# A change to a kernel

A Trainium2 kernel in raw Bass. Each change is traced through the code before it is run; then its result is given, and at the end why.

## The inputs

From the reference program:

~~~python
kernel_name = 'mk_vit_tower_cls_d2_tok_img256_r4_68784e'
~~~

The reference program's inputs, by name, type and shape:

~~~text
x: float32 [128, 1, 96, 96]
cls_tok: float32 [1, 1, 64]
L0_tok_W: float32 [7, 64]
L0_tok_b: float32 [64]
L0_attn_base_phases: float32 [2048, 64]
L0_attn_Wk1: float32 [64, 64]
L0_attn_bk1: float32 [64]
L0_attn_Wk2: float32 [64, 32]
L0_attn_bk2: float32 [32]
L0_attn_Wq1: float32 [64, 64]
L0_attn_bq1: float32 [64]
L0_attn_Wq2: float32 [64, 32]
L0_attn_bq2: float32 [32]
L0_attn_Wvc: float32 [64, 64]
L0_attn_bvc: float32 [64]
L0_attn_Wvp: float32 [64, 64]
L0_attn_bvp: float32 [64]
L0_attn_Wg1: float32 [64, 16]
L0_attn_bg1: float32 [16]
L0_attn_Wg2: float32 [16, 2]
L0_attn_bg2: float32 [2]
L0_attn_ln_g: float32 [64]
L0_attn_ln_b: float32 [64]
L0_attn_Wo: float32 [64, 64]
L0_attn_bo: float32 [64]
L0_ffn_Wg: float32 [8, 64]
L0_ffn_bg: float32 [8]
L0_ffn_W1: float32 [8, 256, 64]
L0_ffn_b1: float32 [8, 256]
L0_ffn_W2: float32 [8, 64, 256]
L0_ffn_b2: float32 [8, 64]
L1_attn_nu_log: float32 [64]
L1_attn_theta_log: float32 [64]
L1_attn_gamma_log: float32 [64]
L1_attn_B_re: float32 [64, 64]
L1_attn_B_im: float32 [64, 64]
L1_attn_C_re: float32 [64, 64]
L1_attn_C_im: float32 [64, 64]
L1_ffn_ln1_w: float32 [64]
L1_ffn_ln2_w: float32 [64]
L1_ffn_wq: float32 [64, 64]
L1_ffn_wk: float32 [32, 64]
L1_ffn_wv: float32 [32, 64]
L1_ffn_wo: float32 [64, 64]
L1_ffn_router_w: float32 [8, 64]
L1_ffn_w1: float32 [8, 170, 64]
L1_ffn_w2: float32 [8, 64, 170]
L1_ffn_w3: float32 [8, 170, 64]
~~~

## The kernel

This version passes the check below. Parts that the changes do not touch are left out, as marked.

~~~python
import numpy as np
import concourse.bass as bass
from concourse import mybir
from contextlib import ExitStack
F32 = mybir.dt.float32
F32R = mybir.dt.float32r
ALU = mybir.AluOpType
ACT = mybir.ActivationFunctionType
AX = mybir.AxisListType
B = 128
D = 64
L = 65
T = 5
NT = L // T
TOK = T * B
HALF = TOK // 2
E = 8
# ... lines 18 to 25 left out
def need(eng, sem, value):
    if not isinstance(value, int) or value > 0:
        eng.wait_ge(sem, value)
# ... lines 29 to 32 left out
        self.nc, self.ctx, self.phase, self.mine = nc, ctx, phase, []
        ctx.callback(self.hand_back)
    def sb(self, name, shape, dt=F32):
        return self.ctx.enter_context(self.nc.sbuf_tensor(f"{self.phase}_{name}", shape, dt))
    def ps(self, name, rows, cols):
        banks = -(-cols // 512)
        return self.ctx.enter_context(self.nc.psum_tensor(f"{self.phase}_{name}", [rows, banks * 512], F32))
    def sems(self, names):
        new = [self.nc.alloc_semaphore(f"{self.phase}_{n}") for n in names.split()]
        self.mine += new
        return new
# ... lines 44 to 48 left out
        self.eng, self.sem, self.total, self.k, self.i, self.per = eng, sem, 0, 0, 0, 0
    def enter(self, i, per):
        self.i, self.per, self.k = i, per, 0
    def leave(self, steps):
        assert self.k == self.per, (self.k, self.per)
        self.total, self.i, self.k, self.per = self.total + steps * self.per, 0, 0, 0
    def leave_straight(self):
        assert not self.per
        self.total, self.k = self.total + self.k, 0
    def link(self, ins):
        ins.then_inc(self.sem, 1)
        self.k += 1
        self.eng.wait_ge(self.sem, self.i * self.per + (self.total + self.k))
# ... lines 62 to 64 left out
        mine = self.i * self.per + (self.total + self.k)
        yield
        self.eng.wait_ge(self.sem, mine)
def norm_statistics(dve, chain, src, cen, sq, stats, rstd_asked, eps=EPS_LN):
    mean, var = stats[:, 0, :], stats[:, 1, :]
    chain.link(dve.tensor_reduce(mean, src, axis=AX.X, op=ALU.add))
# ... lines 71 to 73 left out
    chain.link(dve.tensor_reduce(var, sq, axis=AX.X, op=ALU.add))
# ... lines 75 to 90 left out
EARLY = dict(rowsT=32, ident=B, tokW=512, tokb=512, cls=D, wkq1=128, wkq2=128, bkq2=1, wg1=16, wg2=32, bg2=2, bo0=D, wvc=D,
             wvp=128, phase=L, wo0=128, lng=1, lnb=1, stack2=D, quarter=1, half_pi=1,
             feat_sign=1, sin_scale=1, sin_bias=1, causal0=L, pos_norm=L, descend=T * E)
MIDDLE = dict(up0=CH0 * SPLIT, down0=2 * E * D, gate0=E, gbias0=E, b1=CH0, b2=E // 2)
LATE = dict(up1=2 * CH1 * SPLIT, down1=2 * E * D, gate1=E, ln1=1, ln2=1,
            bN=D, gam=1, nu=1, theta=1, cT=D, c_sign=1, rotJ=128,
            wqx=128, wkx=128, fold=128, ropeq=L, ropek=L, wv=32, wvh=128, wo1=D, mask1=L)
def columns(widths):
    out, at = {}, 0
    for name, w in widths.items():
        out[name] = slice(at, at + w)
        at += w
    return out, at
def tokenizer(nc, x, dram_early, dram_middle, dram_late, early, middle, late, h, minus_half, nT, late_in):
# ... lines 105 to 108 left out
    ec, _ = columns(EARLY)
    with ExitStack() as ctx:
        def sb(name, shape, dt=F32):
            return ctx.enter_context(nc.sbuf_tensor(name, shape, dt))
        def sem(name):
            return ctx.enter_context(nc.semaphore(name))
        images = [sb(f"images{n}", [IMG, GROUP, IMG]) for n in range(GROUPS)]
        filtered = [sb(f"filtered{k}", [128, QUADS, IMG]) for k in range(2)]
        Y = sb("rows_done", [IMG, NR, B])
        Z = sb("maps", [128, GRID * B])
        psF = [ctx.enter_context(nc.psum_tensor(f"ps_rows{k}", [128, 512], F32)) for k in range(2)]
        psT = [ctx.enter_context(nc.psum_tensor(f"ps_turned{k}", [IMG, QUADS, 128], F32)) for k in range(2)]
# ... lines 121 to 124 left out
        rows_mm, rows_out, turned, turned_out = (sem(n) for n in ("rows_mm", "rows_out", "turned", "turned_out"))
# ... lines 126 to 131 left out
            def _(sp):
                sp.dma_start(early[:, first], dram_early[:, first]).then_inc(rows_in, 16)
                for n in range(GROUPS):
                    sp.dma_start(images[n][:, :, :], x[:, n * GROUP:(n + 1) * GROUP, :]).then_inc(x_in[n], 16)
                sp.dma_start(early[:, rest], dram_early[:, rest]).then_inc(early_in, 16)
            @block.gpsimd
            def _(pool):
                pool.memset(minus_half[:, :], -0.5).then_inc(half_set, 1)
                pool.wait_ge(half_set, 1)
                pool.memset(nT[D:, :], 1.0).then_inc(ones, 1)
                pool.wait_ge(early_in, 16)
                pool.dma_start(middle[:, :], dram_middle).then_inc(late_in, 16)
                pool.dma_start(late[:, :], dram_late).then_inc(late_in, 16)
# ... lines 145 to 154 left out
                def turn(n):
                    pe.wait_ge(rows_out, n + 1)
                    need(pe, turned_out, n - 1)
                    for b in range(QUADS):
                        last = pe.transpose(psT[n % 2][:, b, :], filtered[n % 2][:, b, :], early[:, ec["ident"]])
                    last.then_inc(turned, 1)
# ... lines 161 to 182 left out
            def _(act):
                for n in range(GROUPS):
                    act.wait_ge(rows_mm, n + 1)
                    need(act, turned, n - 1)
                    act.copy(filtered[n % 2][:, :, :].rearrange("p b c -> p (b c)"),
                             psF[n % 2][:, 0:QUADS * IMG]).then_inc(rows_out, 1)
                for half in range(2):
                    act.wait_ge(cols_mm, half + 1)
                    act.copy(Z[:, half * 512:(half + 1) * 512], psZ[:, half * 512:(half + 1) * 512]).then_inc(cols_out, 1)
            @block.vector
            def _(dve):
                for n in range(GROUPS):
                    dve.wait_ge(turned, n + 1)
                    into = Y[:, :, n * GROUP:(n + 1) * GROUP].rearrange("c r (q b) -> c r q b", q=QUADS)
                    dve.tensor_copy(into, psT[n % 2][:, :, :].rearrange("c b (q r) -> c r q b", r=NR)).then_inc(turned_out, 1)
                dve.wait_ge(early_in, 16)
                dve.tensor_copy(h[:, 0, :], early[:, ec["cls"]]).then_inc(cls_out, 1)
                for i in range(GRID):
                    dve.wait_ge(tok_mm, i + 1)
                    dve.tensor_tensor(h[:, 1 + GRID * i:1 + GRID * (i + 1), :].rearrange("p j d -> p (j d)"),
                                      psH[i % 2][:, :], early[:, ec["tokb"]], ALU.add).then_inc(tok_out, 1)
def tiles(t, g):
    return t[:, bass.ds(g * TOK, TOK)]
def pieces():
    return [(0, 512), (512, TOK - 512)]
def attention0(nc, early, h, n_all, minus_half, nT, late_in):
    c, _ = columns(EARLY)
    with ExitStack() as ctx:
        sb = Room(nc, ctx, "attention0").sb
# ... lines 212 to 219 left out
def project0(nc, early, c, h, minus_half, nT, phi, gate_diff):
    NG = 16
    with ExitStack() as ctx:
        room = Room(nc, ctx, "project0")
        sb, ps = room.sb, room.ps
# ... lines 225 to 230 left out
        psT, psA, psB, psG = ps("psT", D, TOK), ps("psA", 128, TOK), ps("psB", 128, TOK), ps("psG", B, T * NG)
# ... lines 232 to 240 left out
            def _(pool):
                def add_norm(g):
                    pool.wait_ge(n_set, g + 1)
                    pool.tensor_tensor(moved[:, :, :], n_tile[g % 2][:, :, :],
                                       early[:, c["bo0"]].unsqueeze(1).to_broadcast([B, T, D]), ALU.add).then_inc(moved_set, 1)
                    pool.wait_ge(moved_set, g + 1)
                    tile = h[:, g * T:(g + 1) * T, :]
                    pool.tensor_tensor(tile, tile, moved[:, :, :], ALU.add).then_inc(added, 1)
                    pool.wait_ge(added, g + 1)
                pool.memset(first[:, 0:1], 0.0).then_inc(first_set, 1)
                for g in range(NT):
                    rstd_step(pool, stats[g % 3], minus_half, rstd_asked, rstd, g + 1)
                    if g >= 2:
                        add_norm(g - 2)
                add_norm(NT - 2)
                add_norm(NT - 1)
# ... lines 257 to 350 left out
                        last = pe.transpose(psT[:, t * B:(t + 1) * B], n_tile[g % 2][:, t, :], early[:, c["ident"]])
# ... lines 352 to 387 left out
    for part in two_pi:
# ... lines 389 to 394 left out
        room = Room(nc, ctx, "content0")
        sb, ps = room.sb, room.ps
# ... lines 397 to 407 left out
        def batches(t, i, rows=slice(0, 64)):
# ... lines 409 to 411 left out
            def _(pool):
                pool.memset(kf[64:, :, :], 0.0).then_inc(c_blank, 1)
                pool.memset(qf[64:, :, :], 0.0).then_inc(c_blank, 1)
                pool.memset(val[64:, :, :], 0.0).then_inc(c_blank, 1)
                pool.memset(score[64:, :, :], 0.0).then_inc(c_blank, 1)
# ... lines 417 to 509 left out
def combine0(nc, early, c, h, nT, content, gates, cs, cs_diag, late_in):
    W = 8
    TILES = [(0, 1)] + [(1 + W * k, W) for k in range((L - 1) // W)]
    N = len(TILES)
    with ExitStack() as ctx:
        room = Room(nc, ctx, "combine0")
        sb, ps = room.sb, room.ps
# ... lines 517 to 521 left out
        halves = sb("halves", [B, W])
        psP = ps("psP", 128, W * B)
        psC, psQ, psW = ([ps(f"{name}{k}", B, W * D) for k in range(n)] for name, n in (("psC", 1), ("psQ", 2), ("psW", 1)))
        psN = ps("psN", 128, W // 2 * B)
        psC, psQ, psW = ([x[:, :].rearrange("b (t d) -> b t d", d=D) for x in y] for y in (psC, psQ, psW))
# ... lines 527 to 530 left out
        ident = early[:, c["ident"]]
        def over(x, n):
            return x[:, 0:n].unsqueeze(2).to_broadcast([B, n, D])
        with nc.Block() as block:
            @block.gpsimd
            def _(pool):
                pool.memset(halves[:, :], -0.5).then_inc(half_set, 1)
                pool.wait_ge(half_set, 1)
                for g, (t0, n) in enumerate(TILES):
                    pool.wait_ge(rstd_asked, g + 1)
                    pool.tensor_tensor(stats[g % 2][:, 2, 0:n], stats[g % 2][:, 1, 0:n], halves[:, 0:n], ALU.pow).then_inc(rstd, 1)
                pool.wait_ge(late_in, 32)
            @block.vector
            def _(dve):
                chain = Chain(dve, step)
                def sums(g):
# ... lines 547 to 550 left out
                    for k in range(n):
# ... lines 552 to 554 left out
                        else:
                            ins = dve.scalar_tensor_tensor(z[g % 2][:, k, :], values, turn, before, ALU.mult, ALU.add)
# ... lines 557 to 640 left out
            def _(pe):
# ... lines 642 to 663 left out
                def turn(g):
                    n = TILES[g][1]
                    pe.wait_ge(normed_set, g + 1)
                    need(pe, NT_set, g)
                    if n == 1:
                        last = pe.transpose(psN[0:D, 0:B], normed[g % 2][:, 0, :], ident)
                    else:
                        for k in range(n // 2):
                            last = pe.transpose(psN[:, k * B:(k + 1) * B],
                                                normed[g % 2][:, 2 * k:2 * k + 2, :].rearrange("b t d -> b (t d)"), ident)
                    last.then_inc(N_mm, 1)
# ... lines 675 to 703 left out
    for at, (values, place, top) in enumerate(((val, first, m1), (left, second, m2))):
        over = lambda x: x.unsqueeze(2).to_broadcast([B, T, E])
        yield from chain.spread(dve.tensor_reduce(top, values, axis=AX.X, op=ALU.max))
        yield from chain.spread(dve.tensor_tensor(eq, values, over(top), ALU.is_equal))
        yield from chain.spread(dve.tensor_tensor(ranked, eq, descend, ALU.mult))
        yield from chain.spread(dve.tensor_reduce(best, ranked, axis=AX.X, op=ALU.max))
# ... lines 710 to 713 left out
def over_bodies(eng, body, chain=None, per=0):
# ... lines 715 to 719 left out
    if chain is not None:
        chain.leave(1)
    for g in range(1, NT - 1):
# ... lines 723 to 729 stand in the diff
    PAIRS = E // 2
    KINDS = 1 + layer
    chunks = CHUNKS0 if layer == 0 else CHUNKS1
    units = [(p, half, chunk) for p in range(PAIRS) for half in range(2) for chunk in chunks[p]]
# ... lines 734 to 736 left out
    col_of, piece_ends, at = {}, [], 0
    for p in range(PAIRS):
        for kind in range(KINDS):
# ... lines 740 to 765 left out
    with ExitStack() as ctx:
        room = Room(nc, ctx, f"moe{layer}")
        sb, ps = room.sb, room.ps
        w_hi, w_lo = sb("w_hi", [128, NUP], F32R), sb("w_lo", [128, NUP], F32R)
        w_gate = sb("w_gate", [128, 2 * E], F32R)
        nTr = [sb(f"nT_parts{k}", [128, TOK], F32R) for k in range(2)]
        nrm, split = sb("nrm", [B, T, D]), sb("split", [B, T, 128])
        cen, sq, stats = sb("cen", [B, T, D]), sb("sq", [B, T, D]), sb("stats", [B, 3, T])
        hid = [sb(f"hid{k}", [128, HALF]) for k in range(NHID)]
# ... lines 775 to 780 stand in the diff
        tiny = {k: sb("r_" + k, [B, T]) for k in "m0 m1 m2 best diff ex den rec w2 sum".split()}
        psU = [ps(f"psU{k}", 128, HALF) for k in range(4 if layer == 0 else 5)]
        psY = ps("psY", 128, 1024)[:, :].rearrange("p (x n) -> p x n", x=2)[:, :, 0:HALF]
# ... lines 784 to 798 stand in the diff
            else:
                need(eng, hid_act, g * ACT_PER + (act_upto[u] - (ACT_PER if u < 0 else 0)))
        def wait_ring(eng, g, u):
# ... lines 802 to 821 stand in the diff
            @block.gpsimd
            def _(pool):
# ... lines 824 to 856 stand in the diff
                scale = late[:, c["ln2"]] if layer == 1 else 1.0
                begin = 0
                for end in piece_ends:
                    cols = slice(up_cols.start + begin, up_cols.start + end)
                    act.activation(w_hi[:, begin:end], late[:, cols], ACT.Copy, scale=scale).then_inc(w_hi_set, 1)
                    begin = end
                act.activation(w_gate[:, 0:E], late[:, gate_cols], ACT.Copy, scale=scale).then_inc(w_hi_set, 1)
                def high_parts(g):
                    act.wait_ge(n_set, g + 1)
                    need(act, T_mm, g * len(TURNS))
                    act.copy(split[:, :, 0:D].bitcast(F32R), nrm[:, :, :]).then_inc(hi_set, 1)
                def keep_transposed(g, slot, part):
                    t0, t1 = TURNS[part]
# ... lines 870 to 875 stand in the diff
                        act.activation(tiny["ex"][:, :], tiny["diff"][:, :], ACT.Exp).then_inc(exp_set, 1)
                    else:
                        act.activation(small["prob"][:, :, :], small["d"][:, :, :], ACT.Tanh, scale=0.5).then_inc(exp_set, 1)
# ... lines 879 to 885 stand in the diff
                    else:
                        ins = act.copy(dst, psY)
                    ins.then_inc(y_out, 1)
                def evict(g, u):
                    if layer == 1:
                        act.wait_ge(up_mm, g * UPG + (u + 1))
                        bank = gate_bank[u]
                        before = [v for v in range(u) if gate_bank[v] == bank]
                        wait_evicted(act, g, before[-1] if before else max(v for v in range(UPG) if gate_bank[v] == bank) - UPG)
# ... lines 895 to 900 left out
                                       bias=late[:, c["b1"]][:, k:k + 1]).then_inc(hid_act, 1)
# ... lines 902 to 907 stand in the diff
                            if p > 0:
                                read_y(g, slot, p - 1)
                            elif before:
                                read_y(g - 1, 1 - slot, PAIRS - 1)
# ... lines 912 to 926 left out
            def _(dve):
                chain = Chain(dve, step)
                def norm(g):
# ... lines 930 to 938 left out
                    dve.tensor_scalar(var, var, 1.0 / D, EPS_LN if layer == 0 else EPS_RMS, ALU.mult, ALU.add).then_inc(rstd_asked, 1)
# ... lines 940 to 969 left out
                def end_routing(g):
                    dst = weights[:, bass.ds(g * T, T), :]
                    if layer == 0:
# ... lines 973 to 978 left out
                        dve.tensor_tensor(dst, S["first"], S["second"], ALU.add).then_inc(routed, 1)
                    else:
# ... lines 981 to 996 left out
                        yield from chain.spread(dve.tensor_reduce(V["w2"], S["first"], axis=AX.X, op=ALU.add))
                        yield from chain.spread(dve.scalar_tensor_tensor(V["den"], V["sum"], 1e-9, V["w2"], ALU.mult, ALU.add))
                        yield from chain.spread(dve.reciprocal(V["rec"], V["den"]))
                        dve.tensor_tensor(dst, S["first"], over(V["rec"]), ALU.mult).then_inc(routed, 1)
# ... lines 1001 to 1014 stand in the diff
                        dve.wait_ge(gate_mm, g * UPG + (u + 1))
# ... lines 1016 to 1024 left out
                def body(g, slot, before, front):
                    work = {"a": ask_routing(g), "e": end_routing(g)}
                    if front:
# ... lines 1028 to 1037 stand in the diff
                    for left in work.values():
                        for _ in left:
                            pass
                chain.enter(0, NORM_STEPS)
# ... lines 1042 to 1044 left out
                begin = 0
                for n, end in enumerate(piece_ends + [NUP + E]):
# ... lines 1047 to 1057 left out
                    begin = end
                for _ in first:
                    pass
                chain.leave(1)
                over_bodies(dve, body, chain, NORM_STEPS + ASK_STEPS + END_STEPS)
# ... lines 1063 to 1068 stand in the diff
            def _(pe):
                def transposes(g, part):
                    t0, t1 = TURNS[part]
# ... lines 1072 to 1078 stand in the diff
                        last = pe.transpose(psM[:, (t - t0) * B:(t - t0 + 1) * B], split[:, t, :], ident)
# ... lines 1080 to 1086 stand in the diff
                    last.then_inc(L_mm, 1)
                def up(g, slot, u, first_tile=False):
                    p, half, chunk = units[u]
                    moving = nTr[slot][:, half * HALF:(half + 1) * HALF]
                    if u == 0 or layer == 1 and half == 1 and units[u - 1][1] == 0:
                        pe.wait_ge(nTr_set, g * len(TURNS) + (half + 1 if layer == 1 else 1))
# ... lines 1093 to 1100 left out
                    for psum, kind, done in turns:
                        if kind == 1:
                            before = [v for v in range(u) if gate_bank[v] == gate_bank[u]]
                            wait_evicted(pe, g, before[-1] if before else
# ... lines 1105 to 1109 left out
                def down(g, p):
# ... lines 1111 to 1113 left out
                    if layer == 0:
                        wait_evicted(pe, g, max(u for u in range(last_unit) if on_dve[u] != on_dve[last_unit]))
                    w = late[:, down_cols].rearrange("p (n d) -> p n d", d=D)
                    for half, side, u, block_at, start, stop in downs(p):
# ... lines 1118 to 1127 stand in the diff
                    last.then_inc(out_mm, 1)
                def body(g, slot, before, front):
                    for p, k, u in places():
                        up(g, slot, u, not before)
# ... lines 1132 to 1137 left out
                        if k == DOWN:
                            if p > 0:
# ... lines 1140 to 1151 stand in the diff
                            transposes(g + 1, 1)
                for part in range(len(TURNS)):
                    transposes(0, part)
# ... lines 1155 to 1160 stand in the diff
    c, ec = columns(LATE)[0], columns(EARLY)[0]
    W = 2 * D
    with ExitStack() as ctx:
        room = Room(nc, ctx, "recur")
        sb, ps = room.sb, room.ps
        ex, theta, gam = sb("ex", [128, 1]), sb("theta", [128, 1]), sb("gam", [128, 1])
        ang, turns, trig, mod = sb("ang", [128, 2 * T]), sb("turns", [128, T]), sb("trig", [128, 2, T]), sb("mod", [128, T])
        part, lam = [sb(f"part{k}", [128, W]) for k in range(2)], sb("lambda", [128, T, W])
        in_w, out_w = sb("in_w", [128, D]), sb("out_w", [128, (T + 1) * D])
        into, through, last_through = sb("into", [128, 3 * W]), sb("through", [128, T * D]), sb("last_through", [128, D])
        n_tile, nT = [sb(f"n_tile{k}", [B, T, D]) for k in range(2)], [sb(f"nT{k}", [128, 3, B]) for k in range(2)]
# ... lines 1172 to 1176 left out
        (step, exps, ang_set, trig_set, tg_set, part_set, lam_set, in_set, out_mm, out_set, into_mm, into_set, through_mm,
         through_set, zeros, cen_set, sq_set, rstd_asked, rstd, n_set, T_mm, nT_set, S_mm, s_set, Y_mm, added) = room.sems(
            "step exps ang_set trig_set tg_set part_set lam_set in_set out_mm out_set into_mm into_set through_mm "
            "through_set zeros cen_set sq_set rstd_asked rstd n_set T_mm nT_set S_mm s_set Y_mm added")
        ident = early[:, ec["ident"]]
        powers = early[:, ec["descend"]][:, E - T:E]
        with nc.Block() as block:
            @block.gpsimd
            def _(pool):
                pool.memset(into[0:D, 2 * W:], 0.0).then_inc(zeros, 1)
                pool.memset(last_through[0:D, :], 0.0).then_inc(zeros, 1)
                pool.wait_ge(zeros, 2)
                pool.memset(through[D:, 0:D], 0.0).then_inc(zeros, 1)
                pool.wait_ge(zeros, 3)
                for g in range(NT):
                    rstd_step(pool, stats[g % 3], minus_half, rstd_asked, rstd, g + 1)
# ... lines 1193 to 1354 left out
def attention1(nc, late, early, h, x, minus_half):
    with ExitStack() as ctx:
        sb = Room(nc, ctx, "attention1").sb
        nT, qx, kx = sb("nT", [128, L * B]), sb("queries", [128, L * B]), sb("keys", [128, L * B])
# ... lines 1359 to 1365 stand in the diff
        room = Room(nc, ctx, "project1")
        sb, ps = room.sb, room.ps
        cen, stats = [sb(f"cen{k}", [B, T, D]) for k in range(3)], [sb(f"stats{k}", [B, 5, T]) for k in range(3)]
        sq, halves = sb("sq", [B, T, D]), sb("halves", [B, 2 * T])
        n_tile, k_parts = [sb(f"n_tile{k}", [B, T, D]) for k in range(2)], [sb(f"k_parts{k}", [128, TOK]) for k in range(2)]
        psT, psQ, psK, psF = ps("psT", 128, TOK), ps("psQ", 128, TOK), ps("psK", 128, TOK), ps("psF", 128, TOK)
        (step, half_set, cen_set, sq_set, factors_asked, factors, x_set, n_set, T_mm, nT_set, Q_mm, q_set, K_mm, k_parts_set,
         F_mm, k_set, V_mm, side_set, blank) = room.sems(
# ... lines 1374 to 1376 left out
        def at(t, g):
            return t[:, g * TOK:(g + 1) * TOK]
        with nc.Block() as block:
            @block.gpsimd
            def _(pool):
                pool.memset(halves[:, :], -0.5).then_inc(half_set, 1)
                pool.wait_ge(half_set, 1)
                for g in range(NT):
                    pool.memset(nT[D:, g * TOK:(g + 1) * TOK], 0.0).then_inc(blank, 1)
                    pool.wait_ge(blank, g + 1)
                    pool.wait_ge(factors_asked, 2 * g + 2)
                    two = stats[g % 3][:, 3:5, :].rearrange("b x t -> b (x t)")
                    pool.tensor_tensor(two, stats[g % 3][:, 1:3, :].rearrange("b x t -> b (x t)"), halves[:, :],
                                       ALU.pow).then_inc(factors, 1)
                    pool.wait_ge(factors, g + 1)
            @block.vector
            def _(dve):
# ... lines 1394 to 1400 left out
                def variance(g):
                    total, var, both = stats[g % 3][:, 0, :], stats[g % 3][:, 1, :], stats[g % 3][:, 2, :]
# ... lines 1403 to 1477 left out
                        last = pe.transpose(psT[0:D, t * B:(t + 1) * B], n_tile[g % 2][:, t, :], early[:, ec["ident"]])
# ... lines 1479 to 1511 left out
def heads1(nc, late, early, nT, qx, kx, sides):
    c, ec = columns(LATE)[0], columns(EARLY)[0]
    BF16 = mybir.dt.bfloat16
    HL = NH * L
    TQ = L - 1
    QUAD = 4
    NQ = B // QUAD
    PER = BG // QUAD
    with ExitStack() as ctx:
        room = Room(nc, ctx, "heads1")
        sb, ps = room.sb, room.ps
# ... lines 1523 to 1526 left out
        top, total, inv = ([sb(f"{name}{k}", [128, 2 * NH]) for k in range(2)] for name in ("top", "total", "inv"))
# ... lines 1528 to 1539 left out
        with nc.Block() as block:
            @block.gpsimd
            def _(pool):
                def keys(i):
                    need(pool, S_mm, (i - 1) * PER)
                    for hd in range(NH):
                        rows = slice(32 * hd, 32 * hd + 32)
                        ins = pool.tensor_copy(kb[i % 2][rows, :, hd, :].rearrange("p b t -> p t b"),
                                               by_token(kx)[rows, :, i * BG:(i + 1) * BG])
                    ins.then_inc(kb_set, 1)
                    pool.wait_ge(kb_set, i + 1)
                for i in range(NBG):
                    if i < 2:
                        pool.memset(kb[i][:, :, :, :], 0.0).then_inc(zeroed, 1)
                        pool.wait_ge(zeroed, i + 1)
                    keys(i)
# ... lines 1556 to 1570 left out
                def turn(q):
                    pe.wait_ge(prob_set, q + 1)
                    need(pe, pT_set, q * 2)
                    for pair in range(2):
                        for hd in range(NH):
                            last = pe.transpose(psP[:, pair, hd * 128:(hd + 1) * 128], prob[q % 3][:, pair * NH + hd, :],
                                                early[:, ec["ident"]])
                        last.then_inc(P_mm, 1)
# ... lines 1579 to 1612 left out
                dve.tensor_copy(unit[:, :], early[:, ec["ident"]][:, 0:TQ]).then_inc(consts, 1)
# ... lines 1614 to 1640 left out
            def _(act):
# ... lines 1642 to 1649 left out
                def keep_turned(q):
                    need(act, O_mm, q - 1)
                    for pair in range(2):
                        act.wait_ge(P_mm, q * 2 + (pair + 1))
                        act.copy(probT[q % 2][0:L, pair, :, :].rearrange("s h t -> s (h t)"), psP[:, pair, :]).then_inc(pT_set, 1)
                def keep_outputs(q):
                    act.wait_ge(O_mm, q + 1)
                    into = nT[:, :].rearrange("p (t b) -> p b t", b=B)[:, q * QUAD:(q + 1) * QUAD, 1:]
                    act.copy(into, psO[:, 0:QUAD * TQ].rearrange("p (b t) -> p b t", t=TQ)).then_inc(y_set, 1)
                act.wait_ge(consts, 6)
                for q in range(NQ + 4):
# ... lines 1661 to 1664 left out
                    if q < NQ:
                        exponential(q)
                        if q % PER == 0:
# ... lines 1668 to 1701 stand in the diff
            return ctx.enter_context(nc.sbuf_tensor(name, shape, dt))
        early = sb("early", [128, columns(EARLY)[1]])
        late = sb("late", [128, columns(LATE)[1]])
        h = sb("h", [B, L, D])
# ... lines 1706 to 1724 stand in the diff
    w = np.maximum(0.0, 1.0 - np.abs(at[:, None] - np.arange(n)[None, :]) / scale)
    return w / w.sum(axis=1, keepdims=True)
# ... lines 1727 to 1733 left out
def shape_constants():
# ... lines 1735 to 1737 left out
    rows = np.concatenate([m2 @ lo2 @ lo1, m2 @ hi2 @ lo1, m1 @ lo1, m1 @ hi1])
# ... lines 1739 to 1763 left out
def packed(widths, parts):
    cols, total = columns(widths)
    out = np.zeros((128, total), np.float32)
    for name, at in cols.items():
# ... lines 1768 to 1815 left out
        cols = []
# ... lines 1817 to 1831 left out
        for kind, w in enumerate((f["w1"], f["w3"])):
# ... lines 1833 to 1850 left out
~~~

## The check

Each version is built for the chip and then run in the instruction-level simulator with its race detector on. The run must end, and the outputs must be finite and agree with the reference within bounds. A version can fail by a data race, a semaphore race, a deadlock, NaN or inf, wrong values, a read of memory that it has not written, or a refusal by the build. The simulator fills memory that was never written with NaN and refuses most reads of bytes that still belong to an earlier tile.

## Change 1, to the kernel above

~~~diff
--- before.py
+++ after.py
@@ -723,7 +723,7 @@
         counted(0, 1, lambda: body(g, g % 2, True, True))
         if chain is not None:
             chain.leave(1)
-def moe(nc, layer, late, early, src, resid, out, minus_half):
+def moe(nc, layer, late, early, src, resid, out, minus_half, scratch):
     c, ec = columns(LATE if layer else MIDDLE)[0], columns(EARLY)[0]
     up_cols, down_cols, gate_cols = (c[f"{k}{layer}"] for k in ("up", "down", "gate"))
     NUP = up_cols.stop - up_cols.start
@@ -775,6 +775,8 @@
         sil = [sb(f"silu{k}", [128, HALF]) for k in range(3)] if layer else None
         y = [sb(f"y{k}", [128, PAIRS, TOK]) for k in range(2)]
         scaled = sb("scaled", [B, T, E * D])
+        weightsT, wide = sb("weightsT", [T * E, B]), sb("wide", [128, PAIRS, TOK])
+        total, both = [sb(f"total{k}", [128, TOK]) for k in range(2)], sb("both", [B, T, D])
         sum4, sum2, sum1 = sb("sum4", [B, T, 4 * D]), sb("sum2", [B, T, 2 * D]), sb("sum1", [B, T, D])
         weights = sb("weights", [B, L, E])
         small = {k: sb("r_" + k, [B, T, E]) for k in "val eq ranked left first second d prob".split()}
@@ -784,15 +786,18 @@
         MBANKS = 2 - layer
         psM = ps("psM", 128, MBANKS * 512)
         LOGITS_AT = TOK if layer == 0 else 128
+        WT_AT = 768 if layer == 0 else 256
+        weights_ps = psM[0:T * E, WT_AT:WT_AT + B]
         logits_ps = psM[:, LOGITS_AT:LOGITS_AT + 2 * T * E].rearrange("b (t x e) -> b t e x", x=2, e=E)
         (step, w_hi_set, w_lo_set, rstd_asked, rstd, n_set, hi_set, lo_set, T_mm, nTr_set, L_mm,
          L_read, exp_asked, exp_set, routed, up_mm, gate_mm, hid_act, hid_dve, down_mm, y_out, out_mm, scaled_set,
-         summed, added, stored, pool_step, act_taken) = room.sems(
+         summed, added, stored, pool_step, act_taken, wT_set, wT_out, wide_in, total_set, back_mm, back_read) = room.sems(
             "step w_hi_set w_lo_set rstd_asked rstd n_set hi_set lo_set T_mm nTr_set L_mm "
             "L_read exp_asked exp_set routed up_mm gate_mm hid_act hid_dve down_mm y_out out_mm scaled_set "
-            "summed added stored pool_step act_taken")
+            "summed added stored pool_step act_taken wT_set wT_out wide_in total_set back_mm back_read")
         ident = early[:, ec["ident"]]
         TURNS = [(0, T)] if layer == 0 else [(0, 4), (4, T)]
+        PARTS = len(TURNS)
         def wait_evicted(eng, g, u):
             if on_dve[u]:
                 need(eng, hid_dve, g * DVE_PER + (dve_upto[u] - (DVE_PER if u < 0 else 0)))
@@ -802,20 +807,18 @@
             need(eng, down_mm, g * PAIRS + (units[u][0] - 1))
         if layer == 0:
             LOGITS, DOWN = (0, 2), 4
-            OUTS = [(0, 7), (1, 2), (1, 7), (2, 2), (2, 6)]
+            BACK, READ = [(1, 4)], [(1, 6)]
             TURN = [(3, 2)]
-            WEIGH = [(0, 7), (1, 3), (1, 7), (2, 3), (2, 7)]
-            HI, KEEP, EXP = (1, 5), [(3, 2)], (3, 0)
+            KEEP_W, HI, KEEP, EXP = (0, 6), (1, 5), [(3, 2)], (3, 0)
             NORM_STEPS, ASK_STEPS, END_STEPS = 5, TOP_TWO_LINKS + 1, 5
             SLOTS = {(0, 4): "aannnnnn", (1, 4): "naaaaaa", (2, 4): "naaaaaaa", (3, 4): "eeeeee"}
         else:
-            LOGITS, DOWN = (0, 0), 1
-            OUTS = [(0, 3), (1, 0), (1, 3), (2, 0), (2, 2)]
+            LOGITS, DOWN = (0, 2), 1
+            BACK, READ = [(1, 1), (2, 1)], [(1, 2), (2, 2)]
             TURN = [(3, 1), (3, 3)]
-            WEIGH = OUTS
-            HI, KEEP, EXP = (1, 3), [(3, 1), (3, 3)], (0, 3)
+            KEEP_W, HI, KEEP, EXP = (0, 4), (1, 3), [(3, 1), (3, 3)], (0, 5)
             NORM_STEPS, ASK_STEPS, END_STEPS = 2, 2, 18
-            SLOTS = {(0, 1): "aaaannn", (1, 1): "neeeeee", (2, 1): "neeeeee", (3, 1): "eeeeeee"}
+            SLOTS = {(0, 3): "aaaannn", (1, 1): "neeeeee", (2, 1): "neeeeee", (3, 1): "eeeeeee"}
         def places():
             return [(p, k, first_of[p] + k) for p in range(PAIRS) for k in range(2 * len(chunks[p]))]
         with nc.Block() as block:
@@ -824,33 +827,63 @@
                 chain = Chain(pool, pool_step)
                 def deviation(g):
                     rstd_step(pool, stats, minus_half, rstd_asked, rstd, g + 1)
-                def add_up(g):
+                def add_back(n):
+                    pool.wait_ge(back_read, PARTS * (n + 1))
+                    tile = resid[:, n * T:(n + 1) * T, :]
+                    pool.tensor_tensor(tile, tile, both[:, :, :], ALU.add).then_inc(added, 1)
+                    pool.wait_ge(added, n + 1)
+                def weigh_wide(n):
+                    mine, into = y[n % 2], total[n % 2]
+                    pool.wait_ge(wide_in, 32 * (n + 1))
+                    pool.wait_ge(y_out, PAIRS * (n + 1))
+                    for p in range(PAIRS):
+                        chain.link(pool.tensor_tensor(mine[:, p, :], mine[:, p, :], wide[:, p, :], ALU.mult))
+                        if p == 1:
+                            need(pool, back_mm, PARTS * (n - 1))
+                            chain.link(pool.tensor_tensor(into[:, :], mine[:, 0, :], mine[:, 1, :], ALU.add))
+                        elif p == 2:
+                            chain.link(pool.tensor_tensor(into[:, :], into[:, :], mine[:, 2, :], ALU.add))
+                    pool.tensor_tensor(into[:, :], into[:, :], mine[:, PAIRS - 1, :], ALU.add).then_inc(total_set, 1)
+                def add_last(g):
                     for t in range(T):
-                        pool.wait_ge(scaled_set, g * T + (t + 1))
+                        pool.wait_ge(scaled_set, t + 1)
                         chain.link(pool.tensor_tensor(sum4[:, t, :], scaled[:, t, 0:4 * D], scaled[:, t, 4 * D:8 * D], ALU.add))
-                        pool.sem_inc(summed, 1)
                         chain.link(pool.tensor_tensor(sum2[:, t, :], sum4[:, t, 0:2 * D], sum4[:, t, 2 * D:4 * D], ALU.add))
                         chain.link(pool.tensor_tensor(sum1[:, t, :], sum2[:, t, 0:D], sum2[:, t, D:2 * D], ALU.add))
-                    tile = resid[:, bass.ds(g * T, T), :]
+                    tile = resid[:, g * T:(g + 1) * T, :]
                     pool.tensor_tensor(tile, tile, sum1[:, :, :], ALU.add).then_inc(added, 1)
                     pool.wait_ge(added, g + 1)
                 deviation(0)
-                deviation(1)
-                with pool.Fori(1, NT - 1) as g:
-                    chain.enter(g - 1, 3 * T)
-                    deviation(g + 1)
-                    add_up(g - 1)
-                chain.leave(NT - 2)
-                for g in (NT - 2, NT - 1):
-                    chain.enter(0, 3 * T)
-                    add_up(g)
-                    chain.leave(1)
+                for g in range(NT):
+                    if g < NT - 1:
+                        deviation(g + 1)
+                    if g >= 2:
+                        add_back(g - 2)
+                    if g >= 1:
+                        weigh_wide(g - 1)
+                add_back(NT - 2)
+                add_last(NT - 1)
             @block.sync
             def _(sp):
+                def widen(n):
+                    sp.wait_ge(wT_set, n + 1)
+                    need(sp, wide_in, 32 * n)
+                    sp.dma_start(scratch.rearrange("e t b -> t e b"), weightsT[:, :]).then_inc(wT_out, 16)
+                    sp.wait_ge(wT_out, 16 * (n + 1))
+                    need(sp, total_set, n)
+                    for side in range(2):
+                        rows = scratch.rearrange("(p s) t b -> s p (t b)", s=2)[side:side + 1]
+                        sp.dma_start(wide[D * side:D * side + D, :, :], rows.to_broadcast([D, PAIRS, TOK])).then_inc(wide_in, 16)
+                def store(g):
+                    sp.wait_ge(added, g + 1)
+                    sp.dma_start(out[:, g * T:(g + 1) * T, :], resid[:, g * T:(g + 1) * T, :]).then_inc(stored, 16)
+                for n in range(NT - 1):
+                    widen(n)
+                    if layer == 1 and n >= 1:
+                        store(n - 1)
                 if layer == 1:
-                    with sp.Fori(0, NT) as g:
-                        sp.wait_ge(added, g + 1)
-                        sp.dma_start(out[:, bass.ds(g * T, T), :], resid[:, bass.ds(g * T, T), :]).then_inc(stored, 16)
+                    store(NT - 2)
+                    store(NT - 1)
                     sp.wait_ge(stored, 16 * NT)
             @block.scalar
             def _(act):
@@ -870,6 +903,11 @@
                     act.wait_ge(T_mm, g * len(TURNS) + (part + 1))
                     take_waits(act, act_taken)
                     act.copy(nTr[slot][:, t0 * B:t1 * B], psM[:, 0:(t1 - t0) * B]).then_inc(nTr_set, 1)
+                def keep_weights(n):
+                    act.wait_ge(L_mm, n + 2)
+                    act.wait_ge(L_read, n + 2)
+                    need(act, wT_out, 16 * n)
+                    act.copy(weightsT[:, :], weights_ps).then_inc(wT_set, 1)
                 def exponentials(g):
                     act.wait_ge(exp_asked, g + 1)
                     if layer == 0:
@@ -879,7 +917,7 @@
                 def read_y(g, slot, p):
                     act.wait_ge(down_mm, g * PAIRS + (p + 1))
                     if p == 0:
-                        need(act, out_mm, (g - 1) * T)
+                        need(act, total_set, g - 1)
                     dst = y[slot][:, p, :].rearrange("d (x n) -> d x n", x=2)
                     if layer == 0:
                         ins = act.activation(dst, psY, ACT.Identity, bias=late[:, c["b2"]][:, p:p + 1])
@@ -902,6 +940,8 @@
                 def body(g, slot, before, front):
                     for p, k, u in places():
                         evict(g, u)
+                        if before and (p, k) == KEEP_W:
+                            keep_weights(g - 1)
                         if layer == 1 and front and (p, k) == KEEP[0]:
                             keep_transposed(g + 1, 1 - slot, 0)
                         if k == DOWN:
@@ -1001,14 +1041,19 @@
                     yield
                     dve.wait_ge(routed, g + 1)
                 def weigh(g, t):
-                    dve.wait_ge(out_mm, g * T + (t + 1))
-                    if t == 0:
-                        need(dve, summed, g * T)
+                    dve.wait_ge(out_mm, t + 1)
                     bank = 512 * (t % MBANKS)
                     dve.tensor_tensor(scaled[:, t, :].rearrange("b (e d) -> b e d", e=E),
                                       psM[:, bank:bank + E * D].rearrange("b (e d) -> b e d", e=E),
                                       weights[:, bass.ds(g * T + t, 1), :].squeeze(1).unsqueeze(2).to_broadcast([B, E, D]),
                                       ALU.mult).then_inc(scaled_set, 1)
+                def read_back(n, part):
+                    t0, t1 = TURNS[part]
+                    dve.wait_ge(back_mm, PARTS * n + (part + 1))
+                    if part == 0:
+                        need(dve, added, n)
+                    halves = psM[:, 0:(t1 - t0) * 128].rearrange("b (t s d) -> b t d s", s=2, d=D)
+                    dve.tensor_reduce(both[:, t0:t1, :], halves, axis=AX.X, op=ALU.add).then_inc(back_read, 1)
                 def evict(g, u):
                     if layer == 1:
                         dve.wait_ge(hid_act, g * UPG + (u + 1))
@@ -1028,10 +1073,8 @@
                         work["n"] = norm(g + 1)
                     for p, k, u in places():
                         evict(g, u)
-                        if before:
-                            for t in range(T):
-                                if WEIGH[t] == (p, k):
-                                    weigh(g - 1, t)
+                        if g >= 2 and (p, k) in READ:
+                            read_back(g - 2, READ.index((p, k)))
                         for kind in SLOTS.get((p, k), ""):
                             if kind in work:
                                 next(work[kind], None)
@@ -1063,6 +1106,8 @@
                 chain.enter(0, ASK_STEPS + END_STEPS)
                 body(NT - 1, 0, True, False)
                 chain.leave(1)
+                for part in range(PARTS):
+                    read_back(NT - 2, part)
                 for t in range(T):
                     weigh(NT - 1, t)
             @block.tensor
@@ -1072,7 +1117,8 @@
                     pe.wait_ge(lo_set, g + 1)
                     need(pe, L_read, g)
                     if part == 0:
-                        need(pe, scaled_set, (g - 1) * T)
+                        need(pe, back_read, PARTS * (g - 2))
+                        need(pe, wT_set, g - 1)
                     else:
                         pe.wait_ge(nTr_set, g * len(TURNS) + part)
                     for t in range(t0, t1):
@@ -1080,7 +1126,9 @@
                     last.then_inc(T_mm, 1)
                 def logits(g, slot):
                     pe.wait_ge(nTr_set, (g + 1) * len(TURNS))
-                    need(pe, scaled_set, (g - 1) * T)
+                    if g >= 1:
+                        pe.wait_ge(routed, g)
+                        pe.transpose(weights_ps, weights[:, (g - 1) * T:g * T, :].rearrange("b t e -> b (t e)"), ident)
                     for t in range(T):
                         at = LOGITS_AT + t * 2 * E
                         last = pe.matmul(psM[:, at:at + 2 * E], nTr[slot][:, t * B:(t + 1) * B], w_gate[:, :], start=True, stop=True)
@@ -1118,10 +1166,22 @@
                         last = pe.matmul(psY[64 * side:64 * side + 64, half, :], w[:, block_at, :], hid[hid_of[u]][:, :],
                                          start=start, stop=stop)
                     last.then_inc(down_mm, 1)
+                def back(n, part):
+                    t0, t1 = TURNS[part]
+                    if part == 0:
+                        pe.wait_ge(total_set, n + 1)
+                        pe.wait_ge(L_read, min(n + 3, NT))
+                        pe.wait_ge(wT_set, min(n + 2, NT - 1))
+                    else:
+                        pe.wait_ge(back_read, PARTS * n + part)
+                    for t in range(t0, t1):
+                        last = pe.transpose(psM[:, (t - t0) * 128:(t - t0 + 1) * 128], total[n % 2][:, t * B:(t + 1) * B], ident)
+                    last.then_inc(back_mm, 1)
                 def token_major(g, slot, t):
                     if t == 0:
                         pe.wait_ge(y_out, (g + 1) * PAIRS)
-                    need(pe, scaled_set, g * T + max(t + 1 - MBANKS, 0))
+                        pe.wait_ge(back_read, PARTS * (NT - 1))
+                    need(pe, scaled_set, max(t + 1 - MBANKS, 0))
                     for p in range(PAIRS):
                         at = 512 * (t % MBANKS) + p * 128
                         last = pe.transpose(psM[:, at:at + 128], y[slot][:, p, t * B:(t + 1) * B], ident)
@@ -1140,12 +1200,8 @@
                                 down(g, p - 1)
                             elif before:
                                 down(g - 1, PAIRS - 1)
-                        if before:
-                            for t in range(T):
-                                if OUTS[t] == (p, k):
-                                    if t == 0:
-                                        pe.wait_ge(L_read, g + 1)
-                                    token_major(g - 1, 1 - slot, t)
+                        if g >= 2 and (p, k) in BACK:
+                            back(g - 2, BACK.index((p, k)))
                         if layer == 0 and front and (p, k) == TURN[0]:
                             transposes(g + 1, 0)
                         if layer == 1 and front and (p, k) == TURN[1]:
@@ -1155,6 +1211,8 @@
                 over_bodies(pe, body)
                 body(NT - 1, 0, True, False)
                 down(NT - 1, PAIRS - 1)
+                for part in range(PARTS):
+                    back(NT - 2, part)
                 for t in range(T):
                     token_major(NT - 1, 0, t)
 def recurrence(nc, late, early, h, minus_half):
@@ -1359,7 +1417,7 @@
         sides = sb("values_side", [128, B // 4, L])
         project1(nc, late, early, h, x, minus_half, nT, qx, kx, sides)
         heads1(nc, late, early, nT, qx, kx, sides)
-        output1(nc, late, h, x, nT)
+        output1(nc, late, early, h, x, nT)
 def project1(nc, late, early, h, x, minus_half, nT, qx, kx, sides):
     c, ec = columns(LATE)[0], columns(EARLY)[0]
     with ExitStack() as ctx:
@@ -1668,34 +1726,61 @@
                             keep_values(q // PER)
                 act.wait_ge(first_mm, 1)
                 act.copy(nT[:, 0:B], psO[:, 0:B]).then_inc(first_set, 1)
-def output1(nc, late, h, x, yT):
-    c, _ = columns(LATE)
+def output1(nc, late, early, h, x, yT):
+    c, ec = columns(LATE)[0], columns(EARLY)[0]
+    PAIRS = [(2 * k, 2 if 2 * k + 1 < NT else 1) for k in range((NT + 1) // 2)]
+    NPAIR = len(PAIRS)
     with ExitStack() as ctx:
         room = Room(nc, ctx, "output1")
-        psW = [room.ps(f"psW{k}", B, T * D) for k in range(4)]
-        W_mm, x_set, h_set = room.sems("W_mm x_set h_set")
-        def flat(a, g):
-            return a[:, g * T:(g + 1) * T, :].rearrange("b t d -> b (t d)")
+        sides = [room.sb(f"sides{k}", [128, TOK]) for k in range(2)]
+        psA, psB = ([room.ps(f"{name}{k}", 128, TOK) for k in range(2)] for name in ("psA", "psB"))
+        A_mm, sides_set, B_mm, x_set, h_set = room.sems("A_mm sides_set B_mm x_set h_set")
+        ident = early[:, ec["ident"]]
         with nc.Block() as block:
             @block.tensor
             def _(pe):
-                for g in range(NT):
-                    need(pe, x_set, g - 3)
+                def project(k):
+                    g, n = PAIRS[k]
+                    need(pe, sides_set, k - 1)
+                    for begin, cols in pieces():
+                        for s in range(n):
+                            at = (g + s) * TOK + begin
+                            last = pe.matmul(psA[k % 2][D * s:D * s + D, begin:begin + cols], late[:, c["wo1"]],
+                                             yT[:, at:at + cols], start=True, stop=True)
+                    last.then_inc(A_mm, 1)
+                def turn(k):
+                    rows = D * PAIRS[k][1]
+                    pe.wait_ge(sides_set, k + 1)
+                    need(pe, x_set, k - 1)
                     for t in range(T):
-                        at = (g * T + t) * B
-                        last = pe.matmul(psW[g % 4][:, t * D:(t + 1) * D], yT[:, at:at + B], late[:, c["wo1"]],
-                                         start=True, stop=True)
-                    last.then_inc(W_mm, 1)
+                        last = pe.transpose(psB[k % 2][:, t * 128:t * 128 + rows], sides[k % 2][0:rows, t * B:(t + 1) * B],
+                                            ident[0:rows, 0:rows])
+                    last.then_inc(B_mm, 1)
+                project(0)
+                for k in range(1, NPAIR):
+                    project(k)
+                    turn(k - 1)
+                turn(NPAIR - 1)
+            @block.scalar
+            def _(act):
+                for k in range(NPAIR):
+                    rows = D * PAIRS[k][1]
+                    act.wait_ge(A_mm, k + 1)
+                    need(act, B_mm, k - 1)
+                    act.copy(sides[k % 2][0:rows, :], psA[k % 2][0:rows, 0:TOK]).then_inc(sides_set, 1)
             @block.vector
             def _(dve):
-                for g in range(NT):
-                    dve.wait_ge(W_mm, g + 1)
-                    dve.tensor_tensor(flat(x, g), flat(x, g), psW[g % 4][:, 0:T * D], ALU.add).then_inc(x_set, 1)
-                    if g > 0:
-                        dve.wait_ge(x_set, g)
-                        dve.tensor_tensor(flat(h, g - 1), flat(h, g - 1), flat(x, g - 1), ALU.add).then_inc(h_set, 1)
-                dve.wait_ge(x_set, NT)
-                dve.tensor_tensor(flat(h, NT - 1), flat(h, NT - 1), flat(x, NT - 1), ALU.add).then_inc(h_set, 1)
+                for k, (g, n) in enumerate(PAIRS):
+                    tile = x[:, g * T:(g + n) * T, :].rearrange("b (s t) d -> b t s d", t=T)
+                    turned = psB[k % 2][:, 0:T * 128].rearrange("b (t s d) -> b t s d", s=2, d=D)[:, :, 0:n, :]
+                    dve.wait_ge(B_mm, k + 1)
+                    dve.tensor_tensor(tile, tile, turned, ALU.add).then_inc(x_set, 1)
+            @block.gpsimd
+            def _(pool):
+                for k, (g, n) in enumerate(PAIRS):
+                    tile = slice(g * T, (g + n) * T)
+                    pool.wait_ge(x_set, k + 1)
+                    pool.tensor_tensor(h[:, tile, :], h[:, tile, :], x[:, tile, :], ALU.add).then_inc(h_set, 1)
 def program(nc, x, early_d, middle_d, late_d, out, phases=99):
     with ExitStack() as ctx:
         def sb(name, shape, dt=F32):
@@ -1706,19 +1791,20 @@
         n_all = sb("n_all", [B, L, D])
         minus_half = sb("minus_half", [B, T])
         late_in = ctx.enter_context(nc.semaphore("late_in"))
+        scratch = nc.dram_tensor("routing_weights", (E, T, B), F32, kind="Internal").ap()
         with nc.sbuf_tensor("middle", [128, columns(MIDDLE)[1]], F32) as middle:
             with nc.sbuf_tensor("attention0_nT", [128, L * B], F32) as nT:
                 tokenizer(nc, x, early_d, middle_d, late_d, early, middle, late, h, minus_half, nT, late_in)
                 if phases > 1:
                     attention0(nc, early, h, n_all, minus_half, nT, late_in)
             if phases > 2:
-                moe(nc, 0, middle, early, h, h, None, minus_half)
+                moe(nc, 0, middle, early, h, h, None, minus_half, scratch)
         if phases > 3:
             recurrence(nc, late, early, h, minus_half)
         if phases > 4:
             attention1(nc, late, early, h, n_all, minus_half)
         if phases > 5:
-            moe(nc, 1, late, early, n_all, h, out, minus_half)
+            moe(nc, 1, late, early, n_all, h, out, minus_half, scratch)
 def resize_matrix(n):
     scale = n / GRID
     at = (np.arange(GRID) + 0.5) * scale - 0.5
~~~

### Trace

1. Hunks in order.
- `moe` gains `scratch`. New SBUF: `weightsT` [40,128], `wide` [128,4,640], `total0/1` [128,640], `both` [128,5,64].
- `weights_ps` sits in psM at column 768 (layer 0) or 256 (layer 1). Six semaphores and `PARTS` are added.
- Placement tables change: BACK, READ, KEEP_W; in layer 1, LOGITS (0,2) and EXP (0,5).
- Pool: `add_back`, `weigh_wide`, `add_last`. SP: `widen`, `store`. ACT: `keep_weights`, and `read_y` waits on `total_set`.
- DVE: `read_back`; `weigh` serves only the last tile. PE: weight transpose in `logits`, `back`, and `token_major` only at the end.
- `output1` is rewritten with psA, psB and `sides`. `program` adds a DRAM scratch [8,5,128].

2. Space. New bytes per partition are 512+10240+5120+1280 = 17152. Early is 2245 columns, 8980 B. CH1, SPLIT and NHID are not printed, so no exact total can be formed. With about 11 chunks of 128 and 14 `hid` buffers, layer 1 comes near 178 KB against roughly 208 KiB, which is not a tight case. PSUM in moe keeps the same tensors: 4+2+2 or 5+2+1 banks. In `output1`, psA and psB are two copies of two banks each, 8 in all.

3. Are psM columns disjoint where they live together? Layer 0: logits 640..720, weights 768..896. Layer 1: logits 128..208, weights 256..384. The weight transpose is [128,40] into [40,128], inside one bank. The following matmuls have `start=True` and clear bits, not data, as the Trainium skill states in its PSUM page, so the transposed weights survive.

4. Bank conflicts around `logits(g)`. PE waits for `nTr_set` (ACT has read the transposes). `transposes(g,0)` has already waited for L_read g, back_read PARTS*(g-2)... Body g-1 runs `back(g-3)`, giving back_read PARTS*(g-2), which matches. ACT's `keep_weights(g-1)` waits for L_mm g+1 and L_read g+1, so it reads after the DVE read. `back(g-2)` in body g waits L_read g+1 and wT_set g; `keep_weights(g-1)` supplies the g-th. `transposes(g+1,0)` needs back_read PARTS*(g-1) and wT_set g. Each pair of engines on the bank is ordered.

5. Trips. Body 0: no weight transpose, no keep. Body 1: `logits(1)` waits routed 1, raised by DVE's `end_routing(0)` in body 0. Body 2: `back(0)` waits total_set 1, L_read 3, wT_set 2. Body 12: `back(10)`. Tail: `back(11)` waits total_set 12, L_read min(14,13)=13, wT_set min(13,12)=12; keeps run in bodies 1..12, giving exactly 12. `token_major` then waits back_read PARTS*12, all of them. Closed.

6. Can the pool order deadlock? Iteration g: `deviation(g+1)`, `add_back(g-2)`, `weigh_wide(g-1)`. `back(g-2)` needs total_set g-1, from iteration g-1, whose inputs are `keep_weights(g-2)` and `read_y(g-2,3)`, both in body g-1. `deviation(g+1)` needs the DVE norm of body g, whose evictions do not need `back(g-2)` before (1,4) or (1,1). `add_back(g-2)` needs the READ place of body g. Nothing waits on a later body.

7. Layer 1 places. PE writes part 0 at (1,1) and DVE reads at (1,2). PE part 1 at (2,1) waits back_read 2n+1; DVE reads at (2,2). `transposes` at (3,1) finds 2(g-1). KEEP_W (0,4) needs L_read from DVE slot (0,3), which needs ACT's eviction of (0,3), earlier on ACT. EXP (0,5) follows `exp_asked` from (0,3). Do (0,4) and (0,5) exist? CHUNKS1 is left out; three chunks in pair 0 are required. It cannot be settled here and is a small remaining risk.

8. Semaphores on DMA. `wide_in`: two DMAs of 16 each share it, but `need(sp, wide_in, 32 * n)` in `widen(n)` clears the previous pair first, and consumers wait for the full 32(n+1). `wT_out` has one DMA in flight. Scratch: the write of tile n waits wide_in 32n (earlier reads done), and reads wait wT_out 16(n+1). `wide` is rewritten only after total_set n. `weightsT` is rewritten after wT_out 16n. Between layers, pool's last wide_in wait and the block end close scratch.

9. SP order in layer 1: `widen(n)`, then `store(n-1)` waiting for added n, from pool iteration n+1 before `weigh_wide(n)`. That add needs body n+1's `back(n-1)`, which needs `keep_weights(n)` and not `widen(n+1)`. Stores number 0..10, 11, 12, and `stored` reaches 208. Closed.

10. Buffers. y[n%2] is rewritten by `read_y(g,..,0)` after total_set g-1, meaning tile g-2 is summed. `total[n%2]` is written at p==1 after back_mm PARTS*(n-1), so `back(n-2)` has read it. `both` is rewritten after added n. Pool products and partial sums are linked by `chain.link`, each with its own wait. The final sum is unlinked but signals `total_set`, and its consumers wait on that. The chain on pool is never entered, so total=0, i=0 and k simply grows.

11. Values. Row t*E+e of `weightsT` goes to scratch[e,t,:] through "e t b -> t e b". `wide` rows D*side get expert 2p+side, matching psY rows 64*side and the old "(e d)" layout with block p*128. Column t*B+b agrees with y's (x n). `read_back` reduces s in "b t d s", adding both sides. The last tile uses the old path with weights of tile 12, and scaled_set counts 1..5. The b2 bias is added before weighting, as before.

12. DMA operand forms: the wide source is [1,4,640] broadcast to [64,4,640], equal to its destination. The store into scratch has destination [5,8,128] and source [40,128]. Element counts are both 5120 and traversal orders agree; the SBUF side takes its partitions from dim 0 only, as the Trainium skill's SBUF page demands. Whether the builder insists on equal shapes is not printed.

13. `output1`. `project(k)` writes psA[k%2] after sides_set k-1 (copy k-2 done). The matmul output at partition 64 has 64 rows; groups are in different quadrants. ACT writes `sides` after B_mm k-1. `turn(k)` writes psB after x_set k-1. Last pair k=6: g=12, n=1, rows=64; the transpose fills columns t*128..+64 and DVE reads only s=0, so no unwritten bytes. Transposes are 128 wide at multiples of 128, so none crosses a bank. DVE patterns have three free dims, matching the three 3-D patterns of the tensor_tensor layout. Pool adds x into h after x_set k+1; PSUM is not touched by pool.

14. Weighing: no ordering fault is found. The riskiest new access is PE overwriting psM in `back`, closed by `pe.wait_ge(wT_set, min(n + 2, NT - 1))` together with the L_read wait. What remains is the unequal-rank scratch DMA and the unseen CHUNKS1. The forecast is that the version passes.

Verdict before the run: it passes the check (chance of passing: 80 in 100).

### Result

The version passed the check. It also gave the right result on a Trainium2 chip.

## Why change 1 passed

A near version failed with a data race:

~~~text
PsumBankConflict: PSUM bank conflict (core 0): Activation READ(moe0_psM) and the earlier DVE READ(moe0_psM) both use PSUM bank 7, partitions 0-31, and nothing orders them: the earlier instruction is DVE instruction #423 and engine Activation is only synchronized with DVE instructions through #420.
Prior Instruction I-4276 : DVE TensorReduce wait:S[moe0_L_mm]>=2 out=[dt.float32@moe0_r_val_set:[[40, 128], [1, 40]]] in=[dt.float32@moe0_psM_set+640:[[1024, 128], [16, 5], [1, 8], [8, 2]]] op=AluOpType.add axis=AxisListType.X  update:S[moe0_L_read]++1
[cut]
~~~

From that version to this one:

~~~diff
--- before.py
+++ after.py
@@ -810,5 +810,5 @@
             BACK, READ = [(1, 4)], [(1, 6)]
             TURN = [(3, 2)]
-            KEEP_W, HI, KEEP, EXP = (0, 4), (1, 5), [(3, 2)], (3, 0)
+            KEEP_W, HI, KEEP, EXP = (0, 6), (1, 5), [(3, 2)], (3, 0)
             NORM_STEPS, ASK_STEPS, END_STEPS = 5, TOP_TWO_LINKS + 1, 5
             SLOTS = {(0, 4): "aannnnnn", (1, 4): "naaaaaa", (2, 4): "naaaaaaa", (3, 4): "eeeeee"}
@@ -817,5 +817,5 @@
             BACK, READ = [(1, 1), (2, 1)], [(1, 2), (2, 2)]
             TURN = [(3, 1), (3, 3)]
-            KEEP_W, HI, KEEP, EXP = (0, 3), (1, 3), [(3, 1), (3, 3)], (0, 5)
+            KEEP_W, HI, KEEP, EXP = (0, 4), (1, 3), [(3, 1), (3, 3)], (0, 5)
             NORM_STEPS, ASK_STEPS, END_STEPS = 2, 2, 18
             SLOTS = {(0, 3): "aaaannn", (1, 1): "neeeeee", (2, 1): "neeeeee", (3, 1): "eeeeeee"}
@@ -906,4 +906,5 @@
                 def keep_weights(n):
                     act.wait_ge(L_mm, n + 2)
+                    act.wait_ge(L_read, n + 2)
                     need(act, wT_out, 16 * n)
                     act.copy(weightsT[:, :], weights_ps).then_inc(wT_set, 1)
~~~

The easiest place to break is the new ACT read of `weights_ps`. In layer 0 `psM` holds the logits in columns 640..720 and the turned weights in 768..896, both in its second bank. PE's `L_mm` announces both together, so DVE's logits read and `act.copy(weightsT[:, :], weights_ps)` become ready at the same moment.

The Trainium skill's PSUM page says that two engines on one bank and quadrant collide, reads against reads included. Disjoint columns do not help.

The near version's `keep_weights` waited for `L_mm` and, from n = 1 on, for `wT_out`; neither is raised by DVE or behind a wait for DVE's read, so neither orders the copy after that read. Its message names the pair: an Activation read and the DVE TensorReduce #423, both on bank 7, partitions 0-31. #423 waits `moe0_L_mm` >= 2, reads from `moe0_psM_set+640` and raises `moe0_L_read`. ACT was synchronized with DVE only through #420.

The added `act.wait_ge(L_read, n + 2)` asks for 2 at n = 0, likely the increment that #423 itself makes, so the copy starts after that read has completed. The diff also moves `KEEP_W` to a later place, (0, 4) to (0, 6) and (0, 3) to (0, 4); a later place in ACT's own order does not by itself make ACT wait for that read. The later overwrite by PE is held back by `wT_set`, in `transposes` and in `back`. The bank rule comes from the skill page and the message; the missing order comes from the code.

The trace in hindsight. The forecast was right. Step 4 decided it: it has `keep_weights(g-1)` wait "L_mm g+1 and L_read g+1, so it reads after the DVE read", which is the order that the near version lacked. Step 14 ranks the overwrite in `back` as riskiest; the near run shows the read pair of step 4 to be the tight one.

Step 2's chunk and buffer counts are a guess. Step 5 places the increment of `routed` by partly left-out lines, and step 7 rests on the unseen CHUNKS1.

The pass settles three doubts: SBUF space fits, (0,4) and (0,5) exist in layer 1, and the build accepts the scratch DMA of [40,128] into [5,8,128].

To carry over. When a change adds a second engine's read to a PSUM bank that another engine already reads after the same matmul semaphore, check that one reader waits for the other's completion, even where their columns are disjoint.
